# A change to a kernel

A Trainium2 kernel in raw Bass. Each change is traced through the code before it is run; then its result is given, and at the end why.

## The inputs

From the reference program:

~~~python
kernel_name = 'mk_flamingo_gated_d2_seqx_r4_77de40'
~~~

The reference program's inputs, by name, type and shape:

~~~text
x: float32 [128, 128, 256]
ctx_1024: float32 [128, 128, 256]
mask_Bx1x1xS2_ik0: int32 [128, 1, 1, 128]
g_xattn: float32 [2]
g_ffn: float32 [2]
L0_xattn_Wq: float32 [256, 256]
L0_xattn_bq: float32 [256]
L0_xattn_Wk: float32 [256, 256]
L0_xattn_bk: float32 [256]
L0_xattn_Wv: float32 [256, 256]
L0_xattn_bv: float32 [256]
L0_xattn_Wo: float32 [256, 256]
L0_xattn_bo: float32 [256]
L0_ffn_Wr: float32 [256, 8]
L0_ffn_W1: float32 [8, 256, 1024]
L0_ffn_W2: float32 [8, 1024, 256]
L1_xattn_Wq: float32 [256, 256]
L1_xattn_bq: float32 [256]
L1_xattn_Wk: float32 [256, 256]
L1_xattn_bk: float32 [256]
L1_xattn_Wv: float32 [256, 256]
L1_xattn_bv: float32 [256]
L1_xattn_Wo: float32 [256, 256]
L1_xattn_bo: float32 [256]
L1_ffn_W_fc: float32 [1024, 256]
L1_ffn_ln_w: float32 [1024]
L1_ffn_ln_b: float32 [1024]
L1_ffn_W_proj: float32 [256, 1024]
~~~

## The kernel

This version passes the check below. Parts that the changes do not touch are left out, as marked.

~~~python
from contextlib import ExitStack
import numpy as np
import concourse.bass as bass
from concourse import mybir
F32 = mybir.dt.float32
BF16 = mybir.dt.bfloat16
I32 = mybir.dt.int32
U32 = mybir.dt.uint32
ALU = mybir.AluOpType
ACT = mybir.ActivationFunctionType
AX = mybir.AxisListType
P = 128
D = 256
DC = D // P
H = 16
DH = D // H
HC = H // DC
UNIT = 4
NU = H // UNIT
# ... lines 20 to 37 left out
def first(b, k):
    return isinstance(b, int) and b < k
def last(b, n, k):
    return isinstance(b, int) and b >= n - k
def two_on(b, p, u):
    return (b, p, u + 2) if u + 2 < NU else (b + 1, 1 - p, u + 2 - NU)
def one_back(b, p, u):
    return (b, p, u - 1) if u else (b - 1, 1 - p, NU - 1)
# ... lines 46 to 63 left out
def setup(nc, ctx, K):
    def sb(name, shape, dt=F32):
        return ctx.enter_context(nc.sbuf_tensor(name, shape, dt))
    def sem(name):
        return ctx.enter_context(nc.semaphore(name))
# ... lines 69 to 79 left out
    K.half = sb("half", [P, 1])
# ... lines 81 to 84 left out
    with nc.Block() as block:
        @block.gpsimd
        def _(pool):
# ... lines 88 to 90 left out
            pool.memset(K.half[:, :], -0.5).then_inc(made, 1)
# ... lines 92 to 109 left out
def cross_attention(nc, ctx, K):
    def sb(name, shape, dt=F32):
        return ctx.enter_context(nc.sbuf_tensor(name, shape, dt))
    def psum(name):
        return ctx.enter_context(nc.psum_tensor(name, [P, 512], F32))
    def sem(name):
        return new_signal(nc, K, "a_" + name)
# ... lines 117 to 129 left out
    sbank, tbank, pvbank, fbank, qkbank, bbank = banks[0:2], banks[2:4], banks[4], banks[5], banks[6], banks[7]
# ... lines 131 to 136 left out
    with ExitStack() as prep, nc.Block() as block:
        raw = prep.enter_context(nc.sbuf_tensor("a_raw", [P, 4, DC, D], F32))
        bvb = prep.enter_context(nc.sbuf_tensor("a_bvb", [P, DC, P], F32))
# ... lines 140 to 150 left out
        def _(pool):
# ... lines 152 to 154 left out
            pool.affine_select(out=headmask[:, :, :], in_=headmask[:, :, :], compare_op=ALU.is_ge, fill=0.0,
                               base=0, pattern=[[-DH, HC], [0, P]], channel_multiplier=1).then_inc(hm, 1)
            pool.wait_ge(hm, 3)
            pool.affine_select(out=headmask[:, :, :], in_=headmask[:, :, :], compare_op=ALU.is_ge, fill=0.0,
                               base=DH - 1, pattern=[[DH, HC], [0, P]], channel_multiplier=-1).then_inc(hm, 1)
# ... lines 160 to 168 left out
            mm.then_inc(bias_mm, 1)
        @block.vector
        def _(dve):
            dve.memset(zeros[:, :], 0.0).then_inc(zero_made, 1)
            dve.wait_ge(w_loaded, 16 * 10)
            for c in range(DC):
                cc = dve.tensor_scalar(bvb[:, c, :], K.ones[:, :], bv[:, c:c + 1], None, ALU.mult)
            cc.then_inc(w_ready, 1)
            for i, w in enumerate((wq, wk, wv, wo)):
                dve.wait_ge(w_turned, i + 1)
                dve.tensor_copy(w[:, :, :].rearrange("p c d -> p (c d)"), banks[i][:, :]).then_inc(w_ready, 1)
            dve.wait_ge(bias_mm, 1)
            dve.tensor_tensor(gbias[:, :], banks[4][:, 0:D], bob[:, :], ALU.add).then_inc(w_ready, 1)
            dve.wait_ge(w_ready, 6)
            dve.tensor_scalar(gbias[:, :], gbias[:, :], g, None, ALU.mult).then_inc(w_ready, 1)
            dve.wait_ge(w_ready, 7)
    xin = sb("a_xin", [P, 2, D])
    cin = sb("a_cin", [P, 2, D])
    min_ = sb("a_mask", [P, 2, P], I32)
    xhat = sb("a_xhat", [P, D])
    keep = sb("a_keep", [P, P])
    inv = sb("a_inv", [3, P])
    madd = sb("a_madd", [3, 2, P], BF16)
    ft = sb("a_ft", [P, 2 * D])
# ... lines 193 to 203 stand in the diff
    st1, st2 = sb("a_st1", [P, 6]), sb("a_st2", [P, 6])
    mv1, mv2 = sb("a_mv1", [P, 2]), sb("a_mv2", [P, 2])
    ve1, ve2 = sb("a_ve1", [P, 1]), sb("a_ve2", [P, 1])
    rs1, rs2 = sb("a_rs1", [P, 1]), sb("a_rs2", [P, 1])
    t = sb("a_t", [P, D])
    tT = sb("a_tT", [P, D])
    ld = [sem("ld0"), sem("ld1")]
    zeroed = sem("zeroed")
    bn1, mv1s, ve1s, rs1s = sem("bn1"), sem("mv1"), sem("ve1"), sem("rs1")
    bn2, mv2s, ve2s, rs2s, ln2s = sem("bn2"), sem("mv2"), sem("ve2"), sem("rs2"), sem("ln2")
    pre = sem("preadded")
    invs, madds, keeps = sem("inv"), sem("madd"), sem("keep")
    xhs, fts_mm, fts = sem("xhat"), sem("ft_mm"), sem("ft")
    qkmm, vmm = sem("qk_mm"), sem("v_mm")
    qs, ks, vs, kms = sem("q"), sem("k"), sem("v"), sem("km")
    smm, mxs, negs, exps = sem("scores"), sem("max"), sem("negmax"), sem("exp")
    tmm, pTd, pTa = sem("pt_mm"), sem("pt_dve"), sem("pt_act")
# ... lines 221 to 227 stand in the diff
    with nc.Block() as block:
        @block.sync
        def _(sp):
            for b, p, h in steps(sp, n):
                if not first(b, 2):
                    sp.wait_ge(xhs, b - 1)
                    sp.wait_ge(pre, b - 1)
                    sp.wait_ge(fts_mm, b - 1)
                    sp.wait_ge(keeps, b - 1)
                    sp.wait_ge(invs, b - 1)
                sp.dma_start(xin[:, p, :], xv[bass.ds(b, 1)].rearrange("a p d -> p (a d)")).then_inc(ld[p], 16)
                sp.dma_start(cin[:, p, :], cv[bass.ds(b, 1)].rearrange("a p d -> p (a d)")).then_inc(ld[p], 16)
                sp.dma_start(min_[:, p, :], mask[bass.ds(b, 1), :].rearrange("a s -> (a s)").partition_broadcast(P)
                             ).then_inc(ld[p], 16)
                if isinstance(b, int) and b == 1:
                    for r in range(0, E * K.cap, 512):
                        rows = min(512, E * K.cap - r)
                        sp.dma_start(K.disp[r:r + rows, :].rearrange("(p k) d -> p (k d)", p=P),
                                     zeros[:, 0:rows * D // P]).then_inc(zeroed, 16)
            sp.wait_ge(zeroed, 16 * (-(-E * K.cap // 512)))
        @block.gpsimd
        def _(pool):
            def front(b, p, h):
                pool.wait_ge(mv1s, b + 1)
                pool.sem_inc(K.passed, 1)
                pool.tensor_scalar(ve1[:, :], mv1[:, 1:2], LN_EPS, 1.0, ALU.add, ALU.mult).then_inc(ve1s, 1)
# ... lines 254 to 256 left out
                pool.tensor_tensor(rs1[:, :], ve1[:, :], K.half[:, :], ALU.pow).then_inc(rs1s, 1)
                pool.wait_ge(ld[p], 48 * h + 48)
                pool.tensor_tensor(K.xres[:, bass.ds(b * D, D)], xin[:, p, :], gbias[:, :], ALU.add
                                   ).then_inc(pre, 1)
            def keys(b, p):
                pool.wait_ge(ks, b + 1)
                if not first(b, 2):
                    pool.wait_ge(smm, (b - 1) * NU)
# ... lines 265 to 268 left out
            def after(b):
                pool.wait_ge(mv2s, b + 1)
                pool.sem_inc(K.passed, 1)
                pool.tensor_scalar(ve2[:, :], mv2[:, 1:2], LN_EPS, 1.0, ALU.add, ALU.mult).then_inc(ve2s, 1)
# ... lines 273 to 275 left out
                pool.tensor_tensor(rs2[:, :], ve2[:, :], K.half[:, :], ALU.pow).then_inc(rs2s, 1)
# ... lines 277 to 286 left out
            for b, p, h in steps(pool, n):
                if not last(b, n, 1):
                    keys(b + 1, 1 - p)
                if not last(b, n, 2):
# ... lines 291 to 296 left out
        def _(pe):
            def turn_inputs(b, p, h):
                pe.wait_ge(xhs, b + 1)
                pe.wait_ge(ld[p], 48 * h + 48)
                if not first(b, 1):
                    pe.wait_ge(vs, b)
                for c in range(DC):
                    pe.transpose(fbank[:, c * P:(c + 1) * P], xhat[:, c * P:(c + 1) * P], K.ident[:, :])
                for c in range(DC):
                    mm = pe.transpose(fbank[:, D + c * P:D + (c + 1) * P], cin[:, p, c * P:(c + 1) * P],
# ... lines 307 to 316 left out
                            mm = pe.matmul(qkbank[:, o * D + m * P:o * D + (m + 1) * P],
                                           w[:, c, m * P:(m + 1) * P], ft[:, src + c * P:src + (c + 1) * P],
                                           start=c == 0, stop=c == DC - 1)
                mm.then_inc(qkmm, 1)
            def project_v(b):
                pe.wait_ge(fts, b + 1)
                for c in range(DC):
                    mm = pe.matmul(fbank[:, 0:D], ft[:, D + c * P:D + (c + 1) * P], wv[:, c, :],
                                   start=c == 0, stop=c == DC - 1)
                mm.then_inc(vmm, 1)
            def scores(b, p, u):
                c = u * UNIT // HC
                if u == 0:
                    pe.wait_ge(qs, b + 1)
                    pe.wait_ge(madds, b + 1)
                pe.wait_ge(kms, b * DC + c + 1)
                if u >= 2:
                    pe.wait_ge(exps, b * NU + u - 1)
                elif not first(b, 1):
                    pe.wait_ge(exps, b * NU + u - 1)
                pe.matmul(sbank[u % 2][:, :], ones3[:, :],
                          madd[:, p, :].unsqueeze(1).broadcast_to([3, UNIT, P]), start=True, stop=False)
                pe.matmul(sbank[u % 2][:, :], qT[:, p, c, :], km[:, p, u * UNIT:(u + 1) * UNIT, :],
                          start=False, stop=True).then_inc(smm, 1)
# ... lines 341 to 361 stand in the diff
                if not first(b, 1):
                    pe.wait_ge(lgs, b)
                for c in range(DC):
                    mm = pe.transpose(bbank[:, c * P:(c + 1) * P], co[:, c * P:(c + 1) * P], K.ident[:, :])
                mm.then_inc(cot_mm, 1)
            def out_project(b):
                pe.wait_ge(cots, b + 1)
                for c in range(DC):
                    mm = pe.matmul(bbank[:, D:2 * D], coT[:, c * P:(c + 1) * P], wo[:, c, :],
                                   start=c == 0, stop=c == DC - 1)
                mm.then_inc(ymm, 1)
            def turn_t(b):
                pe.wait_ge(ts, b + 1)
                for c in range(DC):
                    mm = pe.transpose(bbank[:, D + c * P:D + (c + 1) * P], t[:, c * P:(c + 1) * P],
                                      K.ident[:, :])
                mm.then_inc(tt_mm, 1)
            def route(b):
                pe.wait_ge(tts, b + 1)
                for c in range(DC):
                    mm = pe.matmul(bbank[:, 0:E], tT[:, c * P:(c + 1) * P], wr[:, c, :],
                                   start=c == 0, stop=c == DC - 1)
                mm.then_inc(lgmm, 1)
# ... lines 385 to 390 left out
            for b, p, h in steps(pe, n):
                for u in range(NU):
                    if u < 2 or not last(b, n, 1):
                        scores(*two_on(b, p, u))
                    if u == 0 and not last(b, n, 1):
                        project_qk(b + 1)
                    if u == 2 and not first(b, 1):
                        turn_context(b - 1)
                    if u == 3 and not first(b, 1):
                        out_project(b - 1)
                    turn_probs(b, u)
                    if u or not first(b, 1):
                        weigh(*one_back(b, p, u))
                    if u == 0 and not last(b, n, 1):
                        project_v(b + 1)
                    if u == 0 and not first(b, 2):
                        turn_t(b - 2)
                    if u == 1 and not first(b, 2):
                        route(b - 2)
                    if u == 3 and not last(b, n, 2):
                        turn_inputs(b + 2, p, h + 1)
            weigh(n - 1, 1, NU - 1)
            turn_t(n - 2)
            route(n - 2)
            turn_context(n - 1)
            out_project(n - 1)
            turn_t(n - 1)
# ... lines 418 to 430 stand in the diff
                if not first(b, 1):
                    act.wait_ge(vmm, b)
                act.activation(ft[:, :], fbank[:, :], ACT.Copy).then_inc(fts, 1)
            def q_out(b, p):
                act.wait_ge(ks, b + 1)
                if not first(b, 2):
                    act.wait_ge(smm, (b - 1) * NU)
                for c in range(DC):
                    cp = act.activation(qT[:, p, c, :], qkbank[:, c * P:(c + 1) * P], ACT.Identity,
                                        bias=bq[:, c:c + 1])
                cp.then_inc(qs, 1)
            def probs_out(b, u):
# ... lines 443 to 450 stand in the diff
                    act.wait_ge(ymm, b)
                act.activation(coT[:, :], bbank[:, 0:D], ACT.Copy).then_inc(cots, 1)
            def t_out(b):
                act.wait_ge(tt_mm, b + 1)
                if not first(b, 1):
                    act.wait_ge(lgmm, b)
# ... lines 457 to 465 stand in the diff
                        q_out(b + 1, 1 - p)
                    if u == 1 and not first(b, 2):
# ... lines 468 to 478 stand in the diff
            context_out(n - 1)
            t_out(n - 1)
        @block.vector
        def _(dve):
            def stats(b, p, h):
                dve.wait_ge(ld[p], 48 * h + 48)
                dve.sem_inc(K.passed, 1)
                dve.bn_stats(st1[:, :], xin[:, p, :]).then_inc(bn1, 1)
                dve.wait_ge(bn1, b + 1)
                if not first(b, 1):
                    dve.wait_ge(ve1s, b)
                dve.sem_inc(K.passed, 1)
                dve.bn_aggr(mv1[:, :], st1[:, :]).then_inc(mv1s, 1)
                dve.tensor_scalar(inv[:, :], min_[0:3, p, :], 0.0, None, ALU.is_equal).then_inc(invs, 1)
                if not first(b, 1):
                    dve.wait_ge(ks, b)
                dve.tensor_scalar(keep[:, :], min_[:, p, :], 0.0, None, ALU.not_equal).then_inc(keeps, 1)
                dve.wait_ge(invs, b + 1)
                if not first(b, 2):
                    dve.wait_ge(smm, (b - 1) * NU)
                dve.tensor_scalar(madd[:, p, :], inv[:, :], parts[:, 0:1], None, ALU.mult).then_inc(madds, 1)
            def normalise_in(b, p):
                dve.wait_ge(rs1s, b + 1)
                if not first(b, 1):
                    dve.wait_ge(fts_mm, b)
                dve.tensor_scalar(xhat[:, :], xin[:, p, :], mv1[:, 0:1], rs1[:, 0:1], ALU.subtract, ALU.mult
                                  ).then_inc(xhs, 1)
            def unit_max(b, u):
                dve.wait_ge(smm, b * NU + u + 1)
                dve.tensor_reduce(mx[:, u % 2, :], sbank[u % 2][:, :].rearrange("p (a k) -> p a k", k=P),
                                  AX.X, ALU.max).then_inc(mxs, 1)
                dve.wait_ge(mxs, b * NU + u + 1)
                if u >= 2 or not first(b, 1):
# ... lines 512 to 522 stand in the diff
                    dve.wait_ge(kms, b * DC)
                for c in range(DC):
                    cp = dve.scalar_tensor_tensor(kT[:, c, :], qkbank[:, D + c * P:D + (c + 1) * P],
# ... lines 526 to 544 stand in the diff
                dve.wait_ge(pre, b + 1)
                row = K.xres[:, bass.ds(b * D, D)]
                dve.scalar_tensor_tensor(row, bbank[:, D:2 * D], g, row, ALU.mult, ALU.add).then_inc(xress, 1)
                dve.wait_ge(xress, b + 1)
                dve.sem_inc(K.passed, 1)
                dve.bn_stats(st2[:, :], row).then_inc(bn2, 1)
                dve.wait_ge(bn2, b + 1)
                if not first(b, 1):
                    dve.wait_ge(ve2s, b)
                    dve.wait_ge(ln2s, 2 * b)
                dve.sem_inc(K.passed, 1)
                dve.bn_aggr(mv2[:, :], st2[:, :]).then_inc(mv2s, 1)
            def normalise_out(b):
                dve.wait_ge(rs2s, b + 1)
                if not first(b, 1):
                    dve.wait_ge(tt_mm, b)
                dve.tensor_scalar(t[:, :], K.xres[:, bass.ds(b * D, D)], mv2[:, 0:1], rs2[:, 0:1],
                                  ALU.subtract, ALU.mult).then_inc(ts, 1)
            def logits_out(b):
# ... lines 564 to 572 stand in the diff
            v_out(0, 0)
            stats(1, 1, 0)
            normalise_in(1, 1)
            unit_max(0, 0)
            unit_max(0, 1)
            for b, p, h in steps(dve, n):
                for u in range(NU):
                    if u == 0 and not first(b, 2):
                        normalise_out(b - 2)
                    if u < 2 or not last(b, n, 1):
                        b2, _, u2 = two_on(b, p, u)
# ... lines 584 to 593 stand in the diff
                        stats(b + 2, p, h + 1)
                    if u == 1 and not first(b, 2):
                        logits_out(b - 2)
                    if u == 2 and not last(b, n, 2):
# ... lines 598 to 604 stand in the diff
            normalise_out(n - 1)
            logits_out(n - 1)
            dve.wait_ge(lgs, n)
def assign_slots(nc, ctx, K):
    n = K.n
    ne = n * E
    def sb(name, shape, dt=F32):
        return ctx.enter_context(nc.sbuf_tensor("b_" + name, shape, dt))
    def sem(name):
        return new_signal(nc, K, "b_" + name)
    rank = sb("rank", [P, E])
    start = sb("start", [P, E])
    spare = sb("spare", [P, n])
    tri = sb("tri", [P, P], BF16)
    onesb = sb("onesb", [P, P], BF16)
    top = sb("top", [P, n])
    ex = sb("ex", [P, n, E])
    den = sb("den", [P, n])
    pmax = sb("pmax", [P, n])
    eq = sb("eq", [P, n, E])
    hot = sb("hot", [P, n, E])
    hotb = sb("hotb", [P, ne], BF16)
    tot = sb("tot", [P, n, E])
    run = sb("run", [P, n, E])
# ... lines 629 to 634 left out
    W = min(512, ne)
    nb = ne // W
    within = [ctx.enter_context(nc.psum_tensor(f"b_within{i}", [P, 512], F32)) for i in range(nb)]
    total = [ctx.enter_context(nc.psum_tensor(f"b_total{i}", [P, 512], F32)) for i in range(nb)]
    loaded, consts, shifted, exped, onehot, counted, chain = (sem(x) for x in (
        "loaded", "consts", "shifted", "exped", "onehot", "counted", "chain"))
    with nc.Block() as block:
# ... lines 642 to 666 left out
        def _(dve):
            done = [0]
            def link(ins):
                done[0] += 1
                ins.then_inc(chain, 1)
# ... lines 672 to 678 left out
            dve.tensor_tensor(ex[:, :, :], lg, over_experts(top[:, :]), ALU.subtract).then_inc(shifted, 1)
# ... lines 680 to 686 left out
            link(dve.tensor_reduce(den[:, :], ex[:, :, :], AX.X, ALU.add))
            link(dve.reciprocal(pmax[:, :], den[:, :]))
            dve.wait_ge(counted, 1)
            totf = tot[:, :, :].rearrange("p n e -> p (n e)")
            for i in range(nb):
                ins = dve.tensor_copy(totf[:, i * W:(i + 1) * W], total[i][:, 0:W])
            link(ins)
            for e in range(E):
                ins = dve.tensor_tensor_scan(run[:, :, e], K.ones[:, 0:n], tot[:, :, e], 0.0, ALU.mult, ALU.add)
            link(ins)
            link(dve.tensor_tensor(run[:, :, :], run[:, :, :], tot[:, :, :], ALU.subtract))
            posf = pos[:, :, :].rearrange("p n e -> p (n e)")
            runf = run[:, :, :].rearrange("p n e -> p (n e)")
            for i in range(nb):
                ins = dve.tensor_tensor(posf[:, i * W:(i + 1) * W], within[i][:, 0:W], runf[:, i * W:(i + 1) * W],
                                        ALU.add)
            link(ins)
            link(dve.tensor_tensor(pos[:, :, :], pos[:, :, :], hot[:, :, :], ALU.mult))
            link(dve.tensor_reduce(mine[:, :], pos[:, :, :], AX.X, ALU.add))
            link(dve.tensor_tensor(hot[:, :, :], hot[:, :, :], over_rows(start[:, :]), ALU.mult))
            link(dve.tensor_reduce(base[:, :], hot[:, :, :], AX.X, ALU.add))
            link(dve.tensor_scalar(kept[:, :], mine[:, :], float(K.cap), None, ALU.is_le))
            link(dve.tensor_tensor(slotf[:, :], base[:, :], mine[:, :], ALU.add))
            link(dve.tensor_scalar(tmp[:, :], slotf[:, :], float(E * K.cap - 1), None, ALU.min))
            link(dve.tensor_copy(K.read[:, :], tmp[:, :]))
            link(dve.tensor_tensor(slotf[:, :], slotf[:, :], spare[:, :], ALU.subtract))
            link(dve.tensor_tensor(slotf[:, :], slotf[:, :], kept[:, :], ALU.mult))
            link(dve.tensor_tensor(slotf[:, :], slotf[:, :], spare[:, :], ALU.add))
# ... lines 715 to 717 left out
            link(dve.tensor_scalar(tmp[:, :], kept[:, :], -1.0, 1.0, ALU.mult, ALU.add))
            link(dve.tensor_scalar(tmp[:, :], tmp[:, :], g, None, ALU.mult))
            link(dve.tensor_tensor(K.wself[:, :], tmp[:, :], K.ln2[:, :, 1], ALU.mult))
def dispatch(nc, ctx, K):
# ... lines 722 to 726 left out
    with nc.Block() as block:
        @block.vector
        def _(dve):
            for b, p, h in quads(dve, n):
# ... lines 731 to 733 left out
                dve.tensor_scalar(t[:, p, :], K.xres[:, bass.ds(b * D, D)],
                                  K.ln2[:, bass.ds(b, 1), 0:1].rearrange("p a c -> p (a c)"),
                                  K.ln2[:, bass.ds(b, 1), 1:2].rearrange("p a c -> p (a c)"),
                                  ALU.subtract, ALU.mult).then_inc(ready, 1)
# ... lines 738 to 747 left out
def experts(nc, ctx, K):
# ... lines 749 to 752 left out
    def sb(name, shape, dt=F32):
        return ctx.enter_context(nc.sbuf_tensor("d_" + name, shape, dt))
    def psum(name):
        return ctx.enter_context(nc.psum_tensor("d_" + name, [P, 512], F32))
    def sem(name):
        return new_signal(nc, K, "d_" + name)
# ... lines 759 to 769 left out
    rl, tmm, th, tl = sem("rows_loaded"), sem("t_mm"), sem("t_high"), sem("t_low")
    hmm, hh, hl, used, ysd, ysa, stored = (sem(x) for x in (
# ... lines 772 to 777 left out
    with nc.Block() as block:
        @block.sync
        def _(sp):
            sp.dma_start(rows[:, :, :], K.disp[0:G, :].rearrange("(p s) d -> p s d", s=SC)).then_inc(rl, 16)
            with sp.Fori(1, E * ng) as q:
                sp.wait_ge(tmm, q)
                sp.dma_start(rows[:, :, :], K.disp[bass.ds(q * G, G), :].rearrange("(p s) d -> p s d", s=SC)
                             ).then_inc(rl, 16)
            sp.wait_ge(tmm, E * ng)
            sp.dma_start(rows[:, :, :], K.disp[0:G, :].rearrange("(p s) d -> p s d", s=SC)).then_inc(rl, 16)
        @block.gpsimd
        def _(pool):
            def split(e, ep, free):
# ... lines 791 to 802 left out
                pool.tensor_tensor(w1[:, ep, 1, :], w1f[:, :], w1[:, ep, 0, :], ALU.subtract).then_inc(wsplit, 1)
                pool.tensor_tensor(w2[:, ep, 1, :], w2f[:, :], w2[:, ep, 0, :], ALU.subtract).then_inc(wsplit, 1)
# ... lines 805 to 811 left out
        def _(pe):
            def turn():
# ... lines 814 to 817 left out
                mm.then_inc(tmm, 1)
# ... lines 819 to 855 left out
        def _(act):
            act.sem_inc(ysa, 1)
            act.sem_inc(stored, 16)
            def high():
                for c in range(DC):
                    cp = act.activation(tT[:, 0, c, :], tb[c][:, 0:G], ACT.Copy)
                cp.then_inc(th, 1)
            act.wait_ge(tmm, 1)
            high()
            for q, ep, e in groups(act):
                for f in range(FC):
                    act.wait_ge(hmm, q * FC + f + 1)
                    act.wait_ge(used, q * FC + f + 1)
                    act.activation(hT[:, f % RING, 0, :], hb[f % 2][:, 0:G], ACT.Relu).then_inc(hh, 1)
                act.wait_ge(tmm, q + 2)
# ... lines 871 to 874 left out
                for s in range(0, SC, 2):
                    cp = act.activation(ys[:, s, :], yb[s][:, 0:D], ACT.Copy)
# ... lines 877 to 883 left out
        def _(dve):
            dve.sem_inc(hl, 2)
            dve.sem_inc(ysd, 1)
            def low():
                for c in range(DC):
                    cp = dve.tensor_tensor(tT[:, 1, c, :], tb[c][:, 0:G], tT[:, 0, c, :], ALU.subtract)
# ... lines 890 to 892 left out
            for q, ep, e in groups(dve):
                for f in range(FC):
                    dve.wait_ge(hh, q * FC + f + 1)
                    dve.scalar_tensor_tensor(hT[:, f % RING, 1, :], hb[f % 2][:, 0:G], 0.0, hT[:, f % RING, 0, :],
                                             ALU.max, ALU.subtract).then_inc(hl, 1)
# ... lines 898 to 904 left out
def combine_and_correlate(nc, ctx, K):
    n = K.n
    DX = D + 1
    def sb(name, shape, dt=F32):
        return ctx.enter_context(nc.sbuf_tensor("e_" + name, shape, dt))
    def psum(name):
        return ctx.enter_context(nc.psum_tensor("e_" + name, [P, 512], F32))
    def sem(name):
        return new_signal(nc, K, "e_" + name)
# ... lines 914 to 919 left out
    with ExitStack() as prep, nc.Block() as block:
        raw = prep.enter_context(nc.sbuf_tensor("e_raw", [P, 2, DC, D], F32))
        wT = prep.enter_context(nc.sbuf_tensor("e_wT", [P, 2, DC, D], F32))
        bq = prep.enter_context(nc.sbuf_tensor("e_bq", [P, DC], F32))
# ... lines 924 to 953 left out
        def _(dve):
            dve.memset(dc[:, :], 0.0).then_inc(w_ready, 1)
            dve.wait_ge(w_turned, 1)
            for i in range(2):
                ins = dve.tensor_copy(wT[:, i].rearrange("p c d -> p (c d)"), banks[i][:, :])
            ins.then_inc(w_ready, 1)
# ... lines 960 to 988 left out
    with nc.Block() as block:
# ... lines 990 to 997 left out
        def _(pool):
# ... lines 999 to 1004 left out
                    out=eo[:, r, :], out_offset=None, in_=K.eout[:, :],
                    in_offset=bass.IndirectOffsetOnAxis(ap=at[:, r:r + 1], axis=0)).then_inc(got[r], 16)
            def deviation(b, p):
                if not first(b, 1):
                    pool.wait_ge(rss, b)
                pool.wait_ge(mvs, b + 1)
                pool.sem_inc(K.passed, 1)
                pool.tensor_scalar(ve[:, :], mv[:, p, 1:2], LN_EPS, 1.0, ALU.add, ALU.mult).then_inc(ves, 1)
                pool.wait_ge(ves, b + 1)
                if not first(b, 2):
                    pool.wait_ge(xhs, b - 1)
                pool.tensor_tensor(rs[:, p:p + 1], ve[:, :], K.half[:, :], ALU.pow).then_inc(rss, 1)
            for r in range(AHEAD):
                gather(r, r)
            deviation(0, 0)
            for b, r, h in quads(pool, n):
                if not last(b, n, 1):
                    deviation(b + 1, (r + 1) % 2)
                if not last(b, n, AHEAD):
                    gather(b + AHEAD, r)
        @block.tensor
        def _(pe):
            def spectra(b, p, h):
                pe.wait_ge(ctl[p], 16 * h + 16)
# ... lines 1029 to 1034 stand in the diff
                for c in range(DC):
                    mm = pe.matmul(xb[p][:, c * P:(c + 1) * P], xh[:, p, c * P:(c + 1) * P], dft[:, :],
                                   start=True, stop=True)
                mm.then_inc(xfmm, 1)
            def product(b, p):
                pe.wait_ge(xfs, b + 1)
                if not first(b, 2):
                    pe.wait_ge(prods, b - 1)
                for c in range(DC):
                    pe.matmul(gb[p][:, 0:DX], xfT[:, c * P:(c + 1) * P], gm[:, c, :], start=c == 0, stop=False)
# ... lines 1045 to 1052 stand in the diff
            def weigh(b, r, h):
                act.wait_ge(got[r], 16 * h + 16)
                if not first(b, 2):
                    act.wait_ge(xs, b - 1)
                act.activation(u[:, r % 2, :], eo[:, r, :], ACT.Identity, bias=shift[:, bass.ds(b, 1)],
                               scale=K.wexp[:, bass.ds(b, 1)]).then_inc(us, 1)
            act.wait_ge(factors, 2)
            act.wait_ge(preset, 2)
            weigh(0, 0, 0)
            weigh(1, 1, 0)
            for b, r, h in quads(act, n):
                p = r % 2
                if not last(b, n, 2):
                    weigh(b + 2, (r + 2) % AHEAD, h + (r + 2) // AHEAD)
                act.wait_ge(cfmm, b + 1)
                if not first(b, 2):
                    act.wait_ge(prods, b - 1)
                act.activation(cf[:, p, 0:D], cb[p][:, 0:D], ACT.Copy).then_inc(cfs, 1)
                act.wait_ge(xfmm, b + 1)
                if not first(b, 1):
                    act.wait_ge(gmm, b)
                act.activation(xfT[:, :], xb[p][:, 0:D], ACT.Copy).then_inc(xfs, 1)
        @block.vector
        def _(dve):
# ... lines 1077 to 1080 left out
            def update(b, p):
                dve.wait_ge(us, b + 1)
                dve.scalar_tensor_tensor(row_of(b), row_of(b), grow[:, bass.ds(b, 1)], u[:, p, :], ALU.mult, ALU.add
# ... lines 1084 to 1097 left out
            def normalise(b, p):
# ... lines 1099 to 1101 left out
                dve.tensor_scalar(xh[:, p, :], row_of(b), mv[:, p, 0:1], rs[:, p:p + 1],
                                  ALU.subtract, ALU.mult).then_inc(xhs, 1)
            def reduce(b, p):
# ... lines 1105 to 1108 left out
                dve.tensor_tensor_reduce(prod[:, :], gb[p][:, 0:DX], cf[:, p, :], 1.0, 0.0, ALU.mult, ALU.add,
# ... lines 1110 to 1117 left out
            dve.tensor_scalar(grow[:, :], K.wself[:, :], 1.0, None, ALU.add).then_inc(factors, 1)
# ... lines 1119 to 1126 left out
            for b, r, h in quads(dve, n):
                p = r % 2
                if not last(b, n, AHEAD):
                    name_row(b + AHEAD, r)
                if not last(b, n, 1):
# ... lines 1132 to 1135 left out
                if not last(b, n, 1):
# ... lines 1137 to 1139 left out
                if not last(b, n, 1):
# ... lines 1141 to 1145 left out
def pick_delays(nc, ctx, K):
    n = K.n
    def sb(name, shape, dt=F32):
        return ctx.enter_context(nc.sbuf_tensor("f_" + name, shape, dt))
    def sem(name):
        return new_signal(nc, K, "f_" + name)
# ... lines 1152 to 1155 left out
    ex, kept, den, w, twice = sb("ex", [n, P]), sb("kept", [n, P]), sb("den", [n, 1]), sb("w", [n, P]), sb("twice", [n, 2, P])
# ... lines 1157 to 1160 left out
    with nc.Block() as block:
# ... lines 1162 to 1172 left out
        def _(act):
            act.wait_ge(negs, 1)
            act.activation(ex[:, :], mean[:, :], ACT.Exp, bias=neg[:, 0:1]).then_inc(exped, 1)
        @block.vector
        def _(dve):
            done = [0]
            def link(ins):
                done[0] += 1
                ins.then_inc(chain, 1)
# ... lines 1182 to 1194 left out
            link(dve.tensor_reduce(den[:, :], ex[:, :], AX.X, ALU.add))
            link(dve.reciprocal(den[:, :], den[:, :]))
            link(dve.tensor_scalar(w[:, :], ex[:, :], den[:, 0:1], None, ALU.mult))
            for a in range(2):
                ins = dve.tensor_copy(twice[:, a, :], w[:, :])
            ins.then_inc(twices, 1)
def delayed_values(nc, ctx, K):
    n = K.n
    g = K.gates[:, 1:2]
    def sb(name, shape, dt=F32):
        return ctx.enter_context(nc.sbuf_tensor("g_" + name, shape, dt))
    def sem(name):
        return new_signal(nc, K, "g_" + name)
    wvo = sb("wvo", [P, DC, D])
    gbias = sb("gbias", [P, D])
    banks = [ctx.enter_context(nc.psum_tensor(f"g_bank{i}", [P, 512], F32)) for i in range(4)]
    w_loaded, w_turned, w_ready, o_mm = sem("w_loaded"), sem("w_turned"), sem("w_ready"), sem("o_mm")
    with ExitStack() as prep, nc.Block() as block:
        raw = prep.enter_context(nc.sbuf_tensor("g_raw", [P, DC, D], F32))
        wvT = prep.enter_context(nc.sbuf_tensor("g_wvT", [P, DC, D], F32))
        wo = prep.enter_context(nc.sbuf_tensor("g_wo", [P, DC, D], F32))
        bv = prep.enter_context(nc.sbuf_tensor("g_bv", [P, DC], F32))
        bvb = prep.enter_context(nc.sbuf_tensor("g_bvb", [P, DC, P], F32))
# ... lines 1218 to 1237 left out
        def _(dve):
            dve.wait_ge(w_loaded, 64)
            for c in range(DC):
                ins = dve.tensor_scalar(bvb[:, c, :], K.ones[:, :], bv[:, c:c + 1], None, ALU.mult)
            ins.then_inc(w_ready, 1)
# ... lines 1243 to 1247 left out
            dve.tensor_tensor(gbias[:, :], banks[3][:, 0:D], bob[:, :], ALU.add).then_inc(w_ready, 1)
# ... lines 1249 to 1258 left out
    with nc.Block() as block:
# ... lines 1260 to 1269 left out
        def _(pool):
            for b, p, h in steps(pool, n):
                row = K.xres[:, bass.ds(b * D, D)]
                pool.tensor_tensor(row, row, gbias[:, :], ALU.add).then_inc(pre, 1)
# ... lines 1274 to 1296 left out
        def _(act):
            for b, p, h in steps(act, n):
# ... lines 1299 to 1301 left out
                for c in range(DC):
                    last = c * P - 1 if c else None
                    cp = act.activation(aT[:, p, c * P:(c + 1) * P], abank[p][:, (c + 1) * P - 1:last:-1], ACT.Copy)
                cp.then_inc(aTs, 1)
        @block.vector
        def _(dve):
            for b, p, h in steps(dve, n):
# ... lines 1309 to 1311 left out
                dve.scalar_tensor_tensor(row, ybank[p][:, 0:D], g, row, ALU.mult, ALU.add).then_inc(xs, 1)
            dve.wait_ge(xs, n)
def ternary_ffn(nc, ctx, K):
# ... lines 1315 to 1320 left out
    def sb(name, shape, dt=F32):
        return ctx.enter_context(nc.sbuf_tensor("h_" + name, shape, dt))
    def sem(name):
        return new_signal(nc, K, "h_" + name)
# ... lines 1325 to 1328 left out
    banks = [ctx.enter_context(nc.psum_tensor(f"h_bank{i}", [P, 512], F32)) for i in range(8)]
    loaded, chain, absd, summed, tern, turned, w32s, u_mm, ends = (sem(x) for x in (
        "loaded", "chain", "abs_sums", "summed", "ternary", "turned", "w32", "u_mm", "prepared"))
    with ExitStack() as prep, nc.Block() as block:
# ... lines 1333 to 1369 left out
        def _(dve):
            done = [0]
            def link(ins):
                done[0] += 1
                ins.then_inc(chain, 1)
                dve.wait_ge(chain, done[0])
            dve.wait_ge(loaded, 64)
            for k in range(2):
                dve.tensor_reduce(asum[:, k:k + 1], raw[k][:, :], AX.X, ALU.add,
                                  apply_absolute_value=True).then_inc(absd, 1)
            dve.wait_ge(summed, 1)
            link(dve.tensor_scalar(thr[:, :], banks[0][:, 0:2], 1.0 / (FF * D), 1e-6, ALU.mult, ALU.add))
            link(dve.tensor_scalar(thr[:, :], thr[:, :], 0.5, None, ALU.mult))
            link(dve.tensor_scalar(nthr[:, :], thr[:, :], -1.0, None, ALU.mult))
            for k in range(2):
                link(dve.tensor_scalar(low[:, :], raw[k][:, :], nthr[:, k:k + 1], None, ALU.is_lt))
                ins = dve.scalar_tensor_tensor(raw[k][:, :], raw[k][:, :], thr[:, k:k + 1], low[:, :],
                                               ALU.is_gt, ALU.subtract)
                link(ins)
# ... lines 1389 to 1396 left out
            for c in range(4):
                dve.tensor_copy(wp[:, 2 * c:2 * c + 2, :].rearrange("p a d -> p (a d)"), banks[4 + c][:, :])
                ins = dve.tensor_copy(wp32[:, 2 * c:2 * c + 2, :].rearrange("p a d -> p (a d)"),
                                      banks[4 + c][:, :])
            ins.then_inc(w32s, 1)
# ... lines 1402 to 1418 left out
    (bns, mvs, ves, rss, xhs, tmm, th, tl, hmm, hfs, hqs, hh, hl, used, summed1, summed2, sum_mm, m12s, msqs, vars_, ve2s, rs2s,
# ... lines 1420 to 1426 left out
    with nc.Block() as block:
        @block.tensor
        def _(pe):
            def turn(q):
# ... lines 1431 to 1440 left out
                mm.then_inc(tmm, 1)
# ... lines 1442 to 1464 left out
            def sums(q, p):
# ... lines 1466 to 1473 left out
            for q, p, h in steps(pe, nq):
                for f in range(FC):
# ... lines 1476 to 1480 left out
                    if f == 2 and not first(q, 1):
                        sums(q - 1, 1 - p)
                    if f == 4 and not last(q, nq, 1):
# ... lines 1484 to 1486 left out
            sums(nq - 1, 1)
        @block.scalar
        def _(act):
            def high(q, p):
                act.wait_ge(tmm, q + 1)
                if not first(q, 2):
                    act.wait_ge(hmm, (q - 1) * FC)
                for c in range(DC):
                    cp = act.activation(xT[:, p, 0, c, :], tb[c][:, :], ACT.Copy)
                cp.then_inc(th, 1)
            def chunk(q, f):
# ... lines 1498 to 1507 left out
                act.activation(hT[:, f % RH, 0, :], hf[:, f % RG, :], ACT.Copy, scale=lnw[:, f:f + 1]
                               ).then_inc(hh, 1)
                act.activation(hq[:, f % RG, :], hf[:, f % RG, :], ACT.Square).then_inc(hqs, 1)
            def y_out(q, p):
# ... lines 1512 to 1514 left out
                for s in range(SC):
                    cp = act.activation(ysb[:, s, :], y_of(p, s), ACT.Copy)
                cp.then_inc(ys, 1)
            high(0, 0)
            for q, p, h in steps(act, nq):
                for f in range(FC):
                    if f == 6 and not last(q, nq, 1):
# ... lines 1522 to 1527 left out
        def _(pool):
            half4 = K.half[:, 0:1].broadcast_to([P, SC])
            def deviation(q):
                pool.wait_ge(mvs, SC * (q + 1))
                pool.sem_inc(K.passed, 1)
                pool.tensor_scalar(ve[:, :], mv[:, :, 1], LN_EPS, 1.0, ALU.add, ALU.mult).then_inc(ves, 1)
# ... lines 1534 to 1537 left out
            def chunk(q, p, f):
# ... lines 1539 to 1544 left out
                else:
                    pool.wait_ge(summed2, q * FC + f)
                    pool.tensor_tensor(s12[:, p, 1, :], s12[:, p, 1, :], hq[:, f % RG, :], ALU.add
                                       ).then_inc(summed2, 1)
            def deviation2(q):
                pool.wait_ge(vars_, q + 1)
                pool.sem_inc(K.passed, 1)
                pool.tensor_scalar(ve2[:, :], var[:, :], LN_EPS, 1.0, ALU.add, ALU.mult).then_inc(ve2s, 1)
# ... lines 1553 to 1556 left out
            def finish(q):
                for s in range(SC):
                    pool.wait_ge(o2, SC * q + s + 1)
                    pool.tensor_tensor(osb[:, s, :], osb[:, s, :], gu2[:, :], ALU.add).then_inc(o3, 1)
            deviation(0)
            for q, p, h in steps(pool, nq):
                if not last(q, nq, 1):
# ... lines 1564 to 1580 left out
        def _(dve):
# ... lines 1582 to 1593 left out
            def normalise(q):
                dve.wait_ge(rss, q + 1)
                if not first(q, 1):
                    dve.wait_ge(tmm, q)
                for s in range(SC):
                    ins = dve.tensor_scalar(xh[:, s, :], row(q, s), mv[:, s, 0:1], rs[:, s:s + 1],
                                            ALU.subtract, ALU.mult)
                ins.then_inc(xhs, 1)
            def low_part(q, p):
                dve.wait_ge(th, q + 1)
                for c in range(DC):
                    ins = dve.tensor_tensor(xT[:, p, 1, c, :], tb[c][:, :], xT[:, p, 0, c, :], ALU.subtract)
                ins.then_inc(tl, 1)
            def chunk(q, p, f):
                dve.wait_ge(hh, q * FC + f + 1)
                dve.scalar_tensor_tensor(hT[:, f % RH, 1, :], hf[:, f % RG, :], lnw[:, f:f + 1],
                                         hT[:, f % RH, 0, :], ALU.mult, ALU.subtract).then_inc(hl, 1)
# ... lines 1611 to 1614 left out
                else:
                    dve.wait_ge(summed1, q * FC + f)
                    dve.tensor_tensor(s12[:, p, 0, :], s12[:, p, 0, :], hf[:, f % RG, :], ALU.add
                                      ).then_inc(summed1, 1)
            def moments(q):
# ... lines 1620 to 1624 left out
                dve.tensor_tensor(var[:, :], m12[:, SC:2 * SC], msq[:, :], ALU.subtract).then_inc(vars_, 1)
            def add(q):
# ... lines 1627 to 1635 left out
            def add_rows(q, rows):
                for s in rows:
                    dve.scalar_tensor_tensor(osb[:, s, :], ysb[:, s, :], ca[:, s:s + 1], row(q, s),
                                             ALU.mult, ALU.add).then_inc(o1, 1)
                for s in rows:
                    dve.wait_ge(o1, SC * q + s + 1)
                    dve.scalar_tensor_tensor(osb[:, s, :], u1[:, :], cb[:, s:s + 1], osb[:, s, :],
                                             ALU.mult, ALU.add).then_inc(o2, 1)
# ... lines 1644 to 1646 left out
            for q, p, h in steps(dve, nq):
                for f in range(FC):
                    if f == 1 and not last(q, nq, 1):
                        stats(q + 1)
                    if f == 3 and not last(q, nq, 1):
# ... lines 1652 to 1654 left out
                    if f == 5 and not first(q, 1):
                        add(q - 1)
# ... lines 1657 to 1659 left out
                    if f == 6 and not last(q, nq, 1):
# ... lines 1661 to 1663 left out
            add(nq - 1)
# ... lines 1665 to 1749 left out
~~~

## The check

Each version is built for the chip and then run in the instruction-level simulator with its race detector on. The run must end, and the outputs must be finite and agree with the reference within bounds. A version can fail by a data race, a semaphore race, a deadlock, NaN or inf, wrong values, a read of memory that it has not written, or a refusal by the build. The simulator fills memory that was never written with NaN and refuses most reads of bytes that still belong to an earlier tile.

## Change 1, to the kernel above

~~~diff
--- before.py
+++ after.py
@@ -193,11 +193,13 @@
     qT = sb("a_qT", [P, 2, DC, P])
     kT = sb("a_kT", [P, DC, P])
     km = sb("a_km", [P, 2, H, P])
-    va = sb("a_va", [P, 2, H, DH + 1])
+    va = sb("a_va", [P, 2, H, 2, DH], BF16)
+    den = sb("a_den", [P, 2, H])
     negm = sb("a_negm", [P, 2, UNIT])
     mx = sb("a_mx", [P, 2, UNIT])
     pr = sb("a_pr", [P, 2, UNIT, P])
-    pT = sb("a_pT", [P, 2, UNIT, P])
+    pT = sb("a_pT", [P, 2, 2, UNIT, P], BF16)
+    pvsum = sb("a_pvsum", [P, D])
     rden = sb("a_rden", [P, H])
     co = sb("a_co", [P, D])
     coT = sb("a_coT", [P, D])
@@ -221,7 +223,7 @@
     pvs, rdens, cos, cot_mm, cots = sem("pv"), sem("rden"), sem("co"), sem("coT_mm"), sem("coT")
     ymm, xress, ts, tt_mm, tts, lgmm, lgs = (sem("y_mm"), sem("xres"), sem("t"), sem("tT_mm"), sem("tT"),
                                              sem("logit_mm"), sem("logit"))
-    ones_set = sem("ones_set")
+    vhs, pvsums = sem("v_high"), sem("pvsum")
     xv, cv = K.x, K.ctx
     mask = K.mask.rearrange("b x y s -> (b x y) s")
     scale = DH ** -0.5
@@ -341,21 +343,22 @@
             def turn_probs(b, u):
                 pe.wait_ge(exps, b * NU + u + 1)
                 if not first(b, 1) or u >= 2:
-                    half = 2 * b + u // 2
-                    pe.wait_ge(pTd if u % 2 == 0 else pTa, half)
+                    pe.wait_ge(pTd, b * NU + u - 1)
                 for j in range(UNIT):
                     mm = pe.transpose(tbank[u % 2][:, j * P:(j + 1) * P], pr[:, u % 2, j, :], K.ident[:, :])
                 mm.then_inc(tmm, 1)
             def weigh(b, p, u):
-                pe.wait_ge(pTd if u % 2 == 0 else pTa, 2 * b + u // 2 + 1)
+                pe.wait_ge(pTd, b * NU + u + 1)
                 if u == 0:
                     pe.wait_ge(vs, b + 1)
                     if not first(b, 1):
                         pe.wait_ge(cos, b)
                 for j in range(UNIT):
                     hh = u * UNIT + j
-                    mm = pe.matmul(pvbank[:, hh * (DH + 1):(hh + 1) * (DH + 1)], pT[:, u % 2, j, :],
-                                   va[:, p, hh, :], start=True, stop=True)
+                    pe.matmul(pvbank[:, hh * 2 * DH:(hh + 1) * 2 * DH], pT[:, u % 2, 0, j, :],
+                              va[:, p, hh, :, :], start=True, stop=False)
+                    mm = pe.matmul(pvbank[:, hh * 2 * DH:hh * 2 * DH + DH], pT[:, u % 2, 1, j, :],
+                                   va[:, p, hh, 0, :], start=False, stop=True)
                 mm.then_inc(pvs, 1)
             def turn_context(b):
                 pe.wait_ge(cos, b + 1)
@@ -418,13 +421,16 @@
             route(n - 1)
         @block.scalar
         def _(act):
-            def exp_unit(b, u):
+            def exp_unit(b, p, u):
                 act.wait_ge(negs, b * NU + u + 1)
                 if u >= 2 or not first(b, 1):
                     act.wait_ge(tmm, b * NU + u - 1)
+                if u == 0 and not first(b, 2):
+                    act.wait_ge(rdens, b - 1)
                 for j in range(UNIT):
                     ex = act.activation(pr[:, u % 2, j, :], sbank[u % 2][:, j * P:(j + 1) * P], ACT.Exp,
-                                        bias=negm[:, u % 2, j:j + 1], scale=scale)
+                                        bias=negm[:, u % 2, j:j + 1], scale=scale,
+                                        accum_out=den[:, p, u * UNIT + j:u * UNIT + j + 1])
                 ex.then_inc(exps, 1)
             def inputs_out(b):
                 act.wait_ge(fts_mm, b + 1)
@@ -443,8 +449,14 @@
                 act.wait_ge(tmm, b * NU + u + 1)
                 if u >= 2 or not first(b, 1):
                     act.wait_ge(pvs, b * NU + u - 1)
-                act.activation(pT[:, u % 2, :, :].rearrange("p a k -> p (a k)"), tbank[u % 2][:, :],
+                act.activation(pT[:, u % 2, 0, :, :].rearrange("p a k -> p (a k)"), tbank[u % 2][:, :],
                                ACT.Copy).then_inc(pTa, 1)
+            def v_high(b, p):
+                act.wait_ge(vmm, b + 1)
+                if not first(b, 2):
+                    act.wait_ge(pvs, (b - 1) * NU)
+                act.activation(va[:, p, :, 0, :], fbank[:, 0:D].rearrange("p (h d) -> p h d", d=DH), ACT.Copy
+                               ).then_inc(vhs, 1)
             def context_out(b):
                 act.wait_ge(cot_mm, b + 1)
                 if not first(b, 1):
@@ -457,9 +469,10 @@
                 act.activation(tT[:, :], bbank[:, D:2 * D], ACT.Copy).then_inc(tts, 1)
             inputs_out(0)
             q_out(0, 0)
+            v_high(0, 0)
             inputs_out(1)
-            exp_unit(0, 0)
-            exp_unit(0, 1)
+            exp_unit(0, 0, 0)
+            exp_unit(0, 0, 1)
             for b, p, h in steps(act, n):
                 for u in range(NU):
                     if u == 1 and not last(b, n, 1):
@@ -468,11 +481,11 @@
                         t_out(b - 2)
                     if u == 2 and not first(b, 1):
                         context_out(b - 1)
-                    if u % 2 == 1:
-                        probs_out(b, u)
+                    probs_out(b, u)
+                    if u == 0 and not last(b, n, 1):
+                        v_high(b + 1, 1 - p)
                     if u < 2 or not last(b, n, 1):
-                        b2, _, u2 = two_on(b, p, u)
-                        exp_unit(b2, u2)
+                        exp_unit(*two_on(b, p, u))
                     if u == 3 and not last(b, n, 2):
                         inputs_out(b + 2)
             t_out(n - 2)
@@ -512,11 +525,10 @@
                     dve.wait_ge(exps, b * NU + u - 1)
                 dve.tensor_scalar(negm[:, u % 2, :], mx[:, u % 2, :], -scale, None, ALU.mult).then_inc(negs, 1)
             def probs_out(b, u):
-                dve.wait_ge(tmm, b * NU + u + 1)
-                if u >= 2 or not first(b, 1):
-                    dve.wait_ge(pvs, b * NU + u - 1)
-                dve.tensor_copy(pT[:, u % 2, :, :].rearrange("p a k -> p (a k)"), tbank[u % 2][:, :]
-                                ).then_inc(pTd, 1)
+                dve.wait_ge(pTa, b * NU + u + 1)
+                dve.tensor_tensor(pT[:, u % 2, 1, :, :].rearrange("p a k -> p (a k)"), tbank[u % 2][:, :],
+                                  pT[:, u % 2, 0, :, :].rearrange("p a k -> p (a k)"), ALU.subtract
+                                  ).then_inc(pTd, 1)
             def k_out(b):
                 dve.wait_ge(qkmm, b + 1)
                 if not first(b, 1):
@@ -526,19 +538,23 @@
                                                   bk[:, c:c + 1], keep[:, :], ALU.add, ALU.mult)
                 cp.then_inc(ks, 1)
             def v_out(b, p):
-                dve.wait_ge(vmm, b + 1)
-                if not first(b, 2):
-                    dve.wait_ge(pvs, (b - 1) * NU)
-                dve.tensor_copy(va[:, p, :, 0:DH], fbank[:, 0:D].rearrange("p (h d) -> p h d", d=DH)
-                                ).then_inc(vs, 1)
-            def context(b):
+                dve.wait_ge(vhs, b + 1)
+                dve.tensor_tensor(va[:, p, :, 1, :], fbank[:, 0:D].rearrange("p (h d) -> p h d", d=DH),
+                                  va[:, p, :, 0, :], ALU.subtract).then_inc(vs, 1)
+            def context(b, p):
+                dve.wait_ge(exps, (b + 1) * NU)
+                dve.reciprocal(rden[:, :], den[:, p, :]).then_inc(rdens, 1)
                 dve.wait_ge(pvs, (b + 1) * NU)
-                pv = pvbank[:, 0:H * (DH + 1)].rearrange("p (h d) -> p h d", d=DH + 1)
-                dve.reciprocal(rden[:, :], pv[:, :, DH]).then_inc(rdens, 1)
+                pv = pvbank[:, :].rearrange("p (h a d) -> p h a d", a=2, d=DH)
+                sums = pvsum[:, :].rearrange("p (h d) -> p h d", d=DH)
+                dve.tensor_copy(sums, pv[:, :, 1, :]).then_inc(pvsums, 1)
+                dve.wait_ge(pvsums, 2 * b + 1)
+                dve.tensor_tensor(sums, pv[:, :, 0, :], sums, ALU.add).then_inc(pvsums, 1)
                 dve.wait_ge(rdens, b + 1)
+                dve.wait_ge(pvsums, 2 * b + 2)
                 if not first(b, 1):
                     dve.wait_ge(cot_mm, b)
-                dve.tensor_tensor(co[:, :].rearrange("p (h d) -> p h d", d=DH), pv[:, :, 0:DH],
+                dve.tensor_tensor(co[:, :].rearrange("p (h d) -> p h d", d=DH), sums,
                                   rden[:, :].unsqueeze(2).broadcast_to([P, H, DH]), ALU.mult).then_inc(cos, 1)
             def residual(b):
                 dve.wait_ge(ymm, b + 1)
@@ -564,9 +580,6 @@
                 dve.wait_ge(lgmm, b + 1)
                 dve.tensor_copy(K.logits[:, bass.ds(b, 1), :].rearrange("p a e -> p (a e)"), bbank[:, 0:E]
                                 ).then_inc(lgs, 1)
-            for p in range(2):
-                ins = dve.memset(va[:, p, :, DH:DH + 1], 1.0)
-            ins.then_inc(ones_set, 1)
             stats(0, 0, 0)
             normalise_in(0, 0)
             k_out(0)
@@ -584,10 +597,9 @@
                         unit_max(b2, u2)
                     if u == 0 and not last(b, n, 1):
                         k_out(b + 1)
-                    if u % 2 == 0:
-                        probs_out(b, u)
+                    probs_out(b, u)
                     if u == 0 and not first(b, 1):
-                        context(b - 1)
+                        context(b - 1, 1 - p)
                     if u == 0 and not last(b, n, 1):
                         v_out(b + 1, 1 - p)
                     if u == 1 and not last(b, n, 2):
@@ -598,7 +610,7 @@
                         normalise_in(b + 2, p)
                     if u == 3 and not first(b, 1):
                         residual(b - 1)
-            context(n - 1)
+            context(n - 1, 1)
             normalise_out(n - 2)
             logits_out(n - 2)
             residual(n - 1)
@@ -1029,6 +1041,8 @@
                 if not first(b, 2):
                     pe.wait_ge(cfs, b - 1)
                 pe.matmul(cb[p][:, 0:D], dft[:, :], cin[:, p, :], start=True, stop=True).then_inc(cfmm, 1)
+                if not first(b, 1):
+                    product(b - 1, 1 - p)
                 pe.wait_ge(xhs, b + 1)
                 if not first(b, 2):
                     pe.wait_ge(xfs, b - 1)
@@ -1045,8 +1059,6 @@
                 pe.matmul(gb[p][:, 0:DX], dc[:, :], brow[:, :], start=False, stop=True).then_inc(gmm, 1)
             for b, p, h in steps(pe, n):
                 spectra(b, p, h)
-                if not first(b, 1):
-                    product(b - 1, 1 - p)
             product(n - 1, 1)
         @block.scalar
         def _(act):
~~~

### Trace

1. Hunks in order.
- Buffers: `va` becomes bf16 [P,2,H,2,DH]; `pT` becomes bf16 [P,2,2,UNIT,P]; `den` [P,2,H] and `pvsum` [P,D] are new.
- Semaphores: `ones_set` goes; `vhs` and `pvsums` come.
- PE: where `turn_probs` and `weigh` chose between `pTd` and `pTa`, they now wait only on `pTd`, counted per unit. `weigh` issues two matmuls per head into 32-column pieces of `pvbank`.
- ACT: `exp_unit` gains `accum_out=den` and a wait on `rdens`; `probs_out` writes the high half for every u; `v_high` is new.
- DVE: `probs_out` and `v_out` write low halves; `context` reads `den`, copies, adds and multiplies. The memset of ones goes.
- Correlation part, PE: `product(b-1)` moves inside `spectra(b)`, between the `cb` matmul and the wait on `xhs`.

2. Sizes. `va` was 2·16·17·4 = 2176 bytes and is now 2·16·2·16·2 = 2048. `pT` stays at 4096. `den` adds 128 and `pvsum` 1024. Growth is about 1 KiB per partition, which is small. `pvbank` is indexed up to 16·32 = 512 fp32 columns, exactly one bank. There is one more semaphore net; the count of all of them cannot be formed from the printed lines.

3. Operands. DH = 16, so `va[:, p, hh, :, :]` has 32 elements and matches a 32-column output. A 3-D moving operand into a 2-D output already appears in `scores` with `km`. Both matmul operands are bf16. The low halves take one PSUM input and one SBUF input and write SBUF. In `context` the copy reads PSUM once, and the add reads `pv[:, :, 0, :]` from PSUM and `sums` from SBUF. The PSUM page allows one PSUM tensor input per VectorE instruction, and none has two.

4. Do the written bits in `pvbank` give the right sum? Head hh: `start=True` over columns 32hh to 32hh+31 clears the bank's bits, sets these and overwrites. The second matmul, `start=False`, covers 32hh to 32hh+15, whose bits were just set, so it adds. Head hh+1 clears all bits again, but head hh is complete and only bits are cleared, as the Trainium skill says under PSUM. Columns 16 to 31 never see a `stop=True` of their own. The same page says `last_mm` behaves as 0x0, so the data are unaffected; how strictly the simulator tracks the end of a group is left as a small doubt.

5. Arithmetic. Piece 0 is hi·v_hi + lo·v_hi and piece 1 is hi·v_lo; `context` adds them. Of the four products of halves, only lo·v_lo is left out. The denominator was the sum over keys of the transposed probabilities. It is now the sum along the free axis of `pr[:, u % 2, j, :]`, where queries are the partitions and keys the free axis: the same sum. Each head has its own `den` column, written by one activation over all 128 keys.

6. `den` slots. `exp_unit(b,p,u)` writes den[p], and `context(b-1, 1 - p)` reads block b-1's parity. The tail reads 1, as `weigh(n - 1, 1, ...)` also assumes. The reciprocal waits on `exps` (b+1)·NU, so all four units are in. Overwrite by block b+2 starts at u=0 behind `rdens` b+1, which is the reciprocal of block b. Units 1 to 3 follow on ACT's FIFO queue. For blocks 0 and 1 the buffer is fresh.

7. Can the `rdens` wait hang? ACT at block b, u=2 calls `exp_unit(b+1,·,0)` and needs `rdens` ≥ b. DVE issues it in `context(b-1)` at block b, u=0, needing `exps` ≥ 4b, all issued by ACT in block b-1. No cycle.

8. `pT` and `tbank`, b=3, u=0. PE `turn_probs` waits exps 13 and pTd 11, so unit (2,2) has been read by both ACT and DVE (DVE waited on `pTa`). ACT `probs_out` waits tmm 13 and pvs 11, so `weigh(2,2)` has freed slot 0. DVE waits pTa 13, then reads the bank and the high half; the two engines never read the bank together. `weigh(3,0)` waits pTd 13, which covers both halves. For b=0, u=0 and 1, no earlier user exists in this Block.

9. `va`. PE issues `project_v(b+1)` in u=0 after `weigh(b-1,3)`. ACT `v_high(b+1)` waits vmm b+2 and pvs 4b, both issued by then. DVE `v_out` waits vhs b+2, then reads the high half and `fbank`. `turn_inputs(b+2)` waits vs b+2 before overwriting `fbank`. Every element of `va` is written before `weigh` waits on `vs`, so the lost ones leave nothing unwritten; `ones_set` has no printed waiter.

10. Prologue. ACT runs `inputs_out(0)`, `q_out(0,0)`, `v_high(0,0)`, `inputs_out(1)`. PE's prologue is left out, but `turn_inputs(1)` waits `vs` 1, so `project_v(0)` must already precede it. `v_out(0, 0)` comes before `stats(1, 1, 0)` on DVE. No cycle is shown.

11. Steady-state order, block b.
- u=0: DVE runs `k_out(b+1)`, `probs_out(b,0)`, `context(b-1)`, `v_out(b+1)`. PE's `weigh(b-1,3)` needs pTd 4b, from DVE's previous block.
- u=1: ACT's `q_out(b+1)` needs `ks` from u=0, and `t_out(b-2)` needs `turn_t` from u=0. DVE's `probs_out(b,1)` waits for ACT behind them. PE's `weigh(b,0)` needs pTd 4b+1 and cos b, both from u=0.
- u=2: PE's `scores(b+1,0)` needs exp (b,2), issued by ACT at u=0. ACT's `context_out(b-1)` needs `turn_context`, which needs cos b and lgs b-1, from u=0 and u=1.
- u=3: `turn_probs(b,3)` needs pTd 4b+2, from u=1.
Nothing waits forward.

12. `context` hazards. `pvsums` reads 2b+1 and 2b+2, incremented by DVE alone, with a wait before each dependent read. The product waits `rdens` and `pvsums`. `reciprocal` now precedes the `pvs` wait; can it overwrite `rden` while the previous product reads it? `residual(b-1)` at block b, u=3 waits `ymm` b, which follows `out_project`, `cots`, `cot_mm` and `cos` b. That orders it. `pvsum` is covered by the same chain. PE's next write to `pvbank` waits `cos`, after all reads.

13. `product` moved. `product(b-1)` waits xfs b and prods b-2. ACT's xfs b needs xfmm b, from `spectra(b-1)`, and gmm b-1, from `product(b-2)`; neither needs the rest of `spectra(b)`. The `xb[p]` write still waits `xfs` b-1. `product` is a local name defined before any call. Calls remain b = 0..n-1 once each. The printed consumers name `xfmm` and `gmm` separately; DVE's waits at 1099 to 1101 and 1105 to 1108 are left out, so nothing further is claimed of them.

14. Forecast. No fault was met. The riskiest new access is the overwrite of `den` by the accumulator outputs, closed by `act.wait_ge(rdens, b - 1)`; next is the partial second matmul, closed by the bits set one instruction earlier. Residual doubt lies with the group end of columns 16 to 31 and the left-out waits. The version is expected to pass.

Verdict before the run: it passes the check (chance of passing: 85 in 100).

### Result

The version passed the check.

## Why change 1 passed

A near version deadlocked:

~~~text
DeadlockException: Deadlock detected!
simulate(): machine quiescent with 6 timeline(s) still parked — deadlock:
  Core 0: DVE waits for ACT, ACT waits for PE, PE waits for DVE.
  The program has branches, so an instruction said to be still to come may never run.
  Core 0: DVE is stuck at I-2151 (TensorTensor, kernel.py:542): a_v_high (Sem154) is 0 and must be >= 1. ACT I-1659 (Activation, kernel.py:458) would add 1, but comes 10 instructions after I-1646, where ACT is stuck; 7 more instructions would add to it.
[cut]
~~~

From that version to this one:

~~~diff
--- before.py
+++ after.py
@@ -470,8 +470,8 @@
             inputs_out(0)
             q_out(0, 0)
+            v_high(0, 0)
             inputs_out(1)
             exp_unit(0, 0, 0)
             exp_unit(0, 0, 1)
-            v_high(0, 0)
             for b, p, h in steps(act, n):
                 for u in range(NU):
~~~

The easiest place to break is the start-up order on ACT. DVE now runs `v_out(0, 0)` behind `dve.wait_ge(vhs, b + 1)`, and `stats(1, 1, 0)`, `normalise_in(1, 1)` and `unit_max(0, 0)` come after it. So ACT must issue `v_high(0, 0)` before anything that needs those. `inputs_out(1)` waits for `fts_mm` 2, which comes from PE's `turn_inputs(1)`, and that waits for `xhs` 2 and `vs` 1, both from DVE at or after `v_out(0, 0)`. In the passing order `v_high(0, 0)` follows `q_out(0, 0)` and precedes `inputs_out(1)`, so `vhs` rises and no loop forms.

The near version placed it after `inputs_out(1)` and both `exp_unit` calls. Its message shows DVE at I-2151, a TensorTensor waiting for `a_v_high` at 0, with the ACT activation I-1659 still 10 instructions past I-1646. ACT waits for PE and PE for DVE, so I-1646 is likely the wait or copy of `inputs_out(1)`. Even past it, `exp_unit(0, 0, 0)` would need `negs`, which `unit_max(0, 0)` raises only after `v_out(0, 0)`. The deciding rule comes from the code: each engine stops at a wait, and these waits must not close a ring. The message confirms the ring.

On a chip. No chip run of this version is shown, and a pass in the simulator leaves that open.

The trace in hindsight. The forecast was right. Step 10 decided the start-up: it put `v_high(0,0)` before `inputs_out(1)` and `v_out(0, 0)` before `stats(1, 1, 0)`, but never followed the ring that the other order makes. It also inferred PE's prologue, whose lines are left out, from the wait on `vs`. Step 7 is false in "all issued by ACT in block b-1": of the 4b exps, units 0 and 1 of block b-1 are issued in block b-2, at u=2 and u=3, and earlier blocks' units earlier still. The absence of a cycle stands. The pass settles, for the simulator, the doubt about columns 16 to 31, which never see a `stop=True` of their own, and the left-out waits around the moved `product`.

To carry over. When a PSUM evacuation is split so that one engine's low part waits on another engine's new high part, trace the prologue: the high part must be issued before any wait on that engine that depends, even through a third engine, on work queued behind the low part.
